# A change to a kernel

A Trainium2 kernel in Tile. Each change is traced through the code before it is run; then its result is given, and at the end why.

## The inputs

The reference program's inputs, by name, type and shape:

~~~text
x: float32 [64, 1024, 14, 14]
L0_conv_w1: float32 [256, 1024, 1, 1]
L0_conv_b1: float32 [256]
L0_conv_g1: float32 [256]
L0_conv_be1: float32 [256]
L0_conv_w2: float32 [256, 256, 3, 3]
L0_conv_b2: float32 [256]
L0_conv_g2: float32 [256]
L0_conv_be2: float32 [256]
L0_conv_w3: float32 [1024, 256, 1, 1]
L0_conv_b3: float32 [1024]
L0_conv_g3: float32 [1024]
L0_conv_be3: float32 [1024]
L0_conv_residual_scale: float32 [1]
L1_conv_w1: float32 [256, 1024, 1, 1]
L1_conv_b1: float32 [256]
L1_conv_g1: float32 [256]
L1_conv_be1: float32 [256]
L1_conv_w2: float32 [256, 256, 3, 3]
L1_conv_b2: float32 [256]
L1_conv_g2: float32 [256]
L1_conv_be2: float32 [256]
L1_conv_w3: float32 [1024, 256, 1, 1]
L1_conv_b3: float32 [1024]
L1_conv_g3: float32 [1024]
L1_conv_be3: float32 [1024]
L1_conv_residual_scale: float32 [1]
~~~

## The kernel

This version passes the check below.

~~~python
from contextlib import ExitStack
import concourse.bass as bass
import concourse.tile as tile
from concourse import mybir
from concourse._compat import with_exitstack
FP = mybir.dt.float32
AF = mybir.ActivationFunctionType
ALU = mybir.AluOpType
P = 128
N, C, H, W = 64, 1024, 14, 14
HW = H * W
M = 256
CS = C // P
MS = M // P
G = 2
T = N // G
PX = G * HW
HP, WP = H + 2, W + 2
TAPS = [(i, j) for i in range(3) for j in range(3)]
EPS = 1e-5
NPAD = 3
B1, G1, BE1, B2, G2, BE2 = (MS * i for i in range(6))
B3, G3, BE3 = (6 * MS + CS * i for i in range(3))
RS = 6 * MS + 3 * CS
NPAR = RS + 1
@with_exitstack
def bottlenecks(ctx: ExitStack, tc: tile.TileContext, x, w1s, w2s, w3s, pars, out):
    nc = tc.nc
    x_t = x.rearrange("(t i) (p s) h w -> t p i (s h w)", i=G, s=CS)
    out_t = out.rearrange("(t i) (p s) h w -> t p i (s h w)", i=G, s=CS)
    keep = ctx.enter_context(tc.tile_pool(name="keep", bufs=1))
    wpool = ctx.enter_context(tc.tile_pool(name="weights", bufs=1))
    xpool = ctx.enter_context(tc.tile_pool(name="x", bufs=4))
    small = ctx.enter_context(tc.tile_pool(name="small", bufs=2))
    psum = ctx.enter_context(tc.tile_pool(name="psum", bufs=8, space=bass.MemoryType.PSUM))
    dram = ctx.enter_context(tc.tile_pool(name="dram", bufs=1, space=bass.MemoryType.DRAM))
    ys = [keep.tile([P, MS, PX], FP, tag=f"y{t}", name=f"y{t}") for t in range(T)]
    pads = [keep.tile([P, MS, G, HP, WP], FP, tag=f"pad{i}", name=f"pad{i}") for i in range(NPAD)]
    mids = [dram.tile([P, G, CS * HW], FP, tag=f"mid{t}", name=f"mid{t}") for t in range(T)]
    def load_w1(b):
        w = wpool.tile([P, CS, MS, P], FP, tag="w1", name=f"w1_{b}")
        nc.scalar.dma_start(out=w, in_=w1s[b])
        return w
    def load_w2(b):
        w = wpool.tile([P, MS, len(TAPS), MS, P], FP, tag="w2", name=f"w2_{b}")
        nc.sync.dma_start(out=w, in_=w2s[b])
        return w
    def load_w3(b):
        w = wpool.tile([P, MS, CS, P], FP, tag="w3", name=f"w3_{b}")
        nc.sync.dma_start(out=w, in_=w3s[b])
        return w
    def load_x(b, t):
        xt = xpool.tile([P, G, CS, HW], FP, tag="x", name=f"x_{b}_{t}")
        nc.sync.dma_start(out=xt.rearrange("p i s f -> p i (s f)"), in_=x_t[t] if b == 0 else mids[t])
        return xt
    def psum_tile():
        return psum.tile([P, PX], FP, tag="ps", name="ps")
    def conv1(xt, t, w1, par, stats):
        for o in range(MS):
            ps = psum_tile()
            for s in range(CS):
                nc.tensor.matmul(
                    ps.rearrange("p (i f) -> p i f", i=G), w1[:, s, o, :], xt[:, :, s, :],
                    start=(s == 0), stop=(s == CS - 1),
                )
            y = ys[t][:, o, :]
            nc.scalar.activation(y, ps, AF.Identity, bias=par[:, B1 + o : B1 + o + 1])
            nc.vector.bn_stats(stats[:, o, t, :], y)
    def conv2(t, w2, par, aff, stats):
        scale, shift = aff
        pad = pads[t % NPAD]
        for s in range(MS):
            nc.scalar.activation(
                pad[:, s, :, 1 : H + 1, 1 : W + 1],
                ys[t][:, s, :].rearrange("p (i h w) -> p i h w", i=G, h=H),
                AF.Relu, bias=shift[:, s : s + 1], scale=scale[:, s : s + 1],
            )
        for o in range(MS):
            ps = psum_tile()
            for s in range(MS):
                for k, (i, j) in enumerate(TAPS):
                    nc.tensor.matmul(
                        ps.rearrange("p (i h w) -> p i h w", i=G, h=H),
                        w2[:, s, k, o, :], pad[:, s, :, i : i + H, j : j + W],
                        start=(s == 0 and k == 0), stop=(s == MS - 1 and k == len(TAPS) - 1),
                    )
            y = ys[t][:, o, :]
            nc.scalar.activation(y, ps, AF.Identity, bias=par[:, B2 + o : B2 + o + 1])
            nc.vector.bn_stats(stats[:, o, t, :], y)
    def conv3(t, o, w3):
        ps = psum_tile()
        for s in range(MS):
            nc.tensor.matmul(ps, w3[:, s, o, :], ys[t][:, s, :], start=(s == 0), stop=(s == MS - 1))
        return ps
    def norm2_conv3_stats(t, w3, aff, stats):
        scale, shift = aff
        for s in range(MS):
            y = ys[t][:, s, :]
            nc.scalar.activation(y, y, AF.Relu, bias=shift[:, s : s + 1], scale=scale[:, s : s + 1])
        for o in range(CS):
            nc.vector.bn_stats(stats[:, o, t, :], conv3(t, o, w3))
    def residual(b, t, w3, aff):
        scale, shift = aff
        xt = load_x(b, t)
        for o in range(CS):
            ps = conv3(t, o, w3)
            v = xt[:, :, o, :]
            nc.vector.scalar_tensor_tensor(
                v, ps.rearrange("p (i f) -> p i f", i=G), scale[:, o : o + 1], v, ALU.mult, ALU.add
            )
            nc.scalar.activation(v, v, AF.Relu, bias=shift[:, o : o + 1])
        to = mids[t] if b == 0 else out_t[t]
        nc.gpsimd.dma_start(out=to, in_=xt.rearrange("p i s f -> p i (s f)"))
        return xt
    def stats_tile(n, name):
        return keep.tile([P, n, T, nc.vector.BN_STATS_DIM], FP, tag=f"stats{n}", name=name)
    def affine(stats, n, par, g, be, conv_bias=None):
        def tl(name):
            return small.tile([P, n], FP, tag=f"{name}{n}", name=name)
        mv = small.tile([P, n, nc.vector.BN_AGGR_DIM], FP, tag=f"mv{n}", name="mv")
        for o in range(n):
            nc.vector.bn_aggr(mv[:, o, :], stats[:, o, :, :].rearrange("p t f -> p (t f)"))
        v, sd, r, q = tl("v"), tl("sd"), tl("r"), tl("q")
        nc.vector.tensor_scalar(v, mv[:, :, 1], EPS, None, ALU.add)
        nc.scalar.activation(sd, v, AF.Sqrt)
        nc.vector.reciprocal(r, sd)
        nc.vector.tensor_mul(q, r, r)
        nc.vector.tensor_mul(q, q, v)
        nc.vector.tensor_scalar(q, q, -0.5, 1.5, ALU.mult, ALU.add)
        nc.vector.tensor_mul(r, r, q)
        scale, shift, off = tl("scale"), tl("shift"), tl("off")
        nc.vector.tensor_mul(scale, r, par[:, g : g + n])
        if conv_bias is None:
            nc.vector.tensor_scalar(off, mv[:, :, 0], -1.0, None, ALU.mult)
        else:
            bias = par[:, conv_bias : conv_bias + n]
            nc.vector.tensor_add(off, mv[:, :, 0], bias)
            nc.vector.tensor_sub(off, bias, off)
        nc.vector.tensor_mul(shift, off, scale)
        nc.vector.tensor_add(shift, shift, par[:, be : be + n])
        return scale, shift
    def softplus(par):
        a = par[:, RS : RS + 1]
        def tl(name):
            return small.tile([P, 1], FP, tag=name, name=name)
        u, w, l, d, z = tl("u"), tl("w"), tl("l"), tl("d"), tl("z")
        nc.vector.tensor_scalar(u, a, -1.0, None, ALU.mult)
        nc.vector.tensor_tensor(u, u, a, ALU.min)
        nc.scalar.activation(u, u, AF.Exp)
        nc.vector.tensor_scalar(w, u, 1.0, None, ALU.add)
        nc.scalar.activation(l, w, AF.Ln)
        nc.vector.tensor_scalar(d, w, 1.0, None, ALU.subtract)
        nc.vector.tensor_scalar(z, d, 0.0, None, ALU.is_equal)
        nc.vector.tensor_add(d, d, z)
        nc.vector.reciprocal(d, d)
        nc.vector.tensor_mul(l, l, d)
        nc.vector.tensor_add(l, l, z)
        nc.vector.tensor_mul(l, l, u)
        sp = tl("sp")
        nc.vector.tensor_scalar(sp, a, 0.0, None, ALU.max)
        nc.vector.tensor_add(sp, sp, l)
        return sp
    w1 = load_w1(0)
    par = []
    for b in range(2):
        p = keep.tile([P, NPAR], FP, tag=f"par{b}", name=f"par{b}")
        nc.scalar.dma_start(out=p, in_=pars[b])
        par.append(p)
    for pad in pads:
        nc.gpsimd.memset(pad, 0.0)
    stats1 = stats_tile(MS, "stats1_0")
    for t in range(T):
        conv1(load_x(0, t), t, w1, par[0], stats1)
        if t == 2:
            w2, w3 = load_w2(0), load_w3(0)
    w1 = load_w1(1)
    for b in range(2):
        pb = par[b]
        sp = softplus(pb)
        aff = affine(stats1, MS, pb, G1, BE1)
        stats2 = stats_tile(MS, f"stats2_{b}")
        for t in range(T):
            conv2(t, w2, pb, aff, stats2)
        aff = affine(stats2, MS, pb, G2, BE2)
        stats3 = stats_tile(CS, f"stats3_{b}")
        for t in range(T):
            norm2_conv3_stats(t, w3, aff, stats3)
        if b == 0:
            w2 = load_w2(1)
        aff = affine(stats3, CS, pb, G3, BE3, conv_bias=B3)
        for a in aff:
            nc.vector.tensor_scalar(a, a, sp, None, ALU.mult)
        if b == 1:
            for t in range(T):
                residual(b, t, w3, aff)
            return
        stats1 = stats_tile(MS, f"stats1_{b + 1}")
        ahead = residual(b, 0, w3, aff)
        for t in range(T):
            xt, ahead = ahead, residual(b, t + 1, w3, aff) if t + 1 < T else None
            conv1(xt, t, w1, par[b + 1], stats1)
        w3 = load_w3(b + 1)
def kernel(**inputs):
    import numpy as np
    import concourse.bacc as bacc
    from concourse.bass_utils import run_bass_kernel_spmd
    def packed(b):
        def get(name):
            return np.asarray(inputs[f"L{b}_conv_{name}"])
        cols = [get(n).reshape(P, MS) for n in ("b1", "g1", "be1", "b2", "g2", "be2")]
        cols += [get(n).reshape(P, CS) for n in ("b3", "g3", "be3")]
        cols.append(np.broadcast_to(get("residual_scale").reshape(1, 1), (P, 1)))
        w1 = get("w1").reshape(P, MS, P, CS).transpose(2, 3, 1, 0)
        w2 = get("w2").reshape(P, MS, P, MS, len(TAPS)).transpose(2, 3, 4, 1, 0)
        w3 = get("w3").reshape(P, CS, P, MS).transpose(2, 3, 1, 0)
        return {f"w1_{b}": w1, f"w2_{b}": w2, f"w3_{b}": w3, f"par_{b}": np.concatenate(cols, axis=1)}
    arrays = {"x": np.asarray(inputs["x"]), **packed(0), **packed(1)}
    arrays = {f"in_{k}": np.ascontiguousarray(v) for k, v in arrays.items()}
    nc = bacc.Bacc("TRN2", target_bir_lowering=False, num_devices=1)
    aps = {
        k: nc.dram_tensor(k, v.shape, mybir.dt.from_np(v.dtype), kind="ExternalInput").ap()
        for k, v in arrays.items()
    }
    out = nc.dram_tensor("out", (N, C, H, W), FP, kind="ExternalOutput").ap()
    with tile.TileContext(nc) as tc:
        bottlenecks(
            tc, aps["in_x"], *([aps[f"in_{w}_{b}"] for b in range(2)] for w in ("w1", "w2", "w3", "par")), out
        )
    r = run_bass_kernel_spmd(nc, [arrays], core_ids=[0])
    return r.results[0]["out"]
~~~

## The check

Each version is built for the chip and then run in the instruction-level simulator with its race detector on. The run must end, and the outputs must be finite and agree with the reference within bounds. A version can fail by a data race, a semaphore race, a deadlock, NaN or inf, wrong values, a read of memory that it has not written, or a refusal by the build. The simulator fills memory that was never written with NaN and refuses most reads of bytes that still belong to an earlier tile. Tile gives a tile its slot at its first write; tiles of one tag take their slots in the order in which the code first writes them, while other ready work may be reordered; a deadlock over slots is found when the kernel is built. The race detector takes semaphore waits and drains, with what follows from them, as order. Queue order serves between TensorE's matmuls and transposes, except in the row-tile case below; on another engine it does not order a compute instruction's write after an earlier compute instruction's read, whatever the distance. It also counts as data races, when nothing orders them, two engines on one PSUM bank and 32-partition quadrant, reads included; two matmuls from different row tiles of one tiling mode into one bank and quadrant; and two Pool instructions in which different Q7 cores both read or both write the same 16 partitions, the cores being counted from each operand's start partition. A wait on an engine's compute instruction covers its earlier compute instructions. Most reads of SBUF or PSUM bytes last written under another tensor's name are refused, padding included.

## Change 1, to the kernel above

~~~diff
--- before.py
+++ after.py
@@ -1,7 +1,7 @@
 from contextlib import ExitStack
 import concourse.bass as bass
 import concourse.tile as tile
-from concourse import mybir
+from concourse import masks, mybir
 from concourse._compat import with_exitstack
 FP = mybir.dt.float32
 AF = mybir.ActivationFunctionType
@@ -18,11 +18,16 @@
 HP, WP = H + 2, W + 2
 TAPS = [(i, j) for i in range(3) for j in range(3)]
 EPS = 1e-5
-NPAD = 3
+NPAD = 2
+NPX = N * HW
+CH = 2
+NT = NPX // (CH * P)
+NZT = 4
 B1, G1, BE1, B2, G2, BE2 = (MS * i for i in range(6))
 B3, G3, BE3 = (6 * MS + CS * i for i in range(3))
 RS = 6 * MS + 3 * CS
 NPAR = RS + 1
+NROW = M
 @with_exitstack
 def bottlenecks(ctx: ExitStack, tc: tile.TileContext, x, w1s, w2s, w3s, pars, out):
     nc = tc.nc
@@ -34,7 +39,10 @@
     small = ctx.enter_context(tc.tile_pool(name="small", bufs=2))
     psum = ctx.enter_context(tc.tile_pool(name="psum", bufs=8, space=bass.MemoryType.PSUM))
     dram = ctx.enter_context(tc.tile_pool(name="dram", bufs=1, space=bass.MemoryType.DRAM))
-    ys = [keep.tile([P, MS, PX], FP, tag=f"y{t}", name=f"y{t}") for t in range(T)]
+    y_all = keep.tile([P, MS, NPX], FP, tag="y", name="y")
+    ys = [y_all[:, :, t * PX : (t + 1) * PX] for t in range(T)]
+    zts = [keep.tile([P, CH, M + 1], FP, tag=f"zt{i}", name=f"zt{i}") for i in range(NZT)]
+    ident = keep.tile([P, P], FP, tag="ident", name="ident")
     pads = [keep.tile([P, MS, G, HP, WP], FP, tag=f"pad{i}", name=f"pad{i}") for i in range(NPAD)]
     mids = [dram.tile([P, G, CS * HW], FP, tag=f"mid{t}", name=f"mid{t}") for t in range(T)]
     def load_w1(b):
@@ -53,8 +61,8 @@
         xt = xpool.tile([P, G, CS, HW], FP, tag="x", name=f"x_{b}_{t}")
         nc.sync.dma_start(out=xt.rearrange("p i s f -> p i (s f)"), in_=x_t[t] if b == 0 else mids[t])
         return xt
-    def psum_tile():
-        return psum.tile([P, PX], FP, tag="ps", name="ps")
+    def psum_tile(n=PX):
+        return psum.tile([P, 512], FP, tag="ps", name="ps")[:, :n]
     def conv1(xt, t, w1, par, stats):
         for o in range(MS):
             ps = psum_tile()
@@ -92,13 +100,79 @@
         for s in range(MS):
             nc.tensor.matmul(ps, w3[:, s, o, :], ys[t][:, s, :], start=(s == 0), stop=(s == MS - 1))
         return ps
-    def norm2_conv3_stats(t, w3, aff, stats):
+    def norm2(t, aff):
         scale, shift = aff
         for s in range(MS):
             y = ys[t][:, s, :]
             nc.scalar.activation(y, y, AF.Relu, bias=shift[:, s : s + 1], scale=scale[:, s : s + 1])
+    def gram(aff, crow):
+        g0 = psum.tile([P, 512], FP, tag="ps", name="g0")[:, : M + 1]
+        g1 = psum.tile([P, 512], FP, tag="ps", name="g1")[:, : P + 1]
+        normed = 0
+        def products(k, zt):
+            for c in range(CH):
+                first, last = k == 0 and c == 0, k == NT - 1 and c == CH - 1
+                nc.tensor.matmul(g0, zt[:, c, 0:P], zt[:, c, :], start=first, stop=last)
+                nc.tensor.matmul(g1, zt[:, c, P:M], zt[:, c, P:], start=first, stop=last)
+        before = None
+        for k in range(NT):
+            while normed * PX < (k + 1) * CH * P:
+                norm2(normed, aff)
+                normed += 1
+            tp = psum_tile(CH * M)
+            for c in range(CH):
+                px = slice((k * CH + c) * P, (k * CH + c + 1) * P)
+                for s in range(MS):
+                    nc.tensor.transpose(tp[:, (c * MS + s) * P : (c * MS + s + 1) * P], y_all[:, s, px], ident)
+            zt = zts[k % NZT]
+            nc.vector.tensor_tensor(
+                zt[:, :, :M], tp.rearrange("p (c m) -> p c m", c=CH),
+                crow[:, None, :].to_broadcast([P, CH, M]), ALU.subtract,
+            )
+            if before is not None:
+                products(*before)
+            before = k, zt
+        products(*before)
+        return g0, g1
+    def conv3_stats(grams, w3, ccol, mv):
+        g0p, g1p = grams
+        g0 = keep.tile([P, M + 1], FP, tag="g0", name="g0")
+        g1 = keep.tile([P, P + 1], FP, tag="g1", name="g1")
+        off = keep.tile([P, P], FP, tag="goff", name="goff")
+        nc.vector.tensor_scalar(g0, g0p, 1.0 / NPX, None, ALU.mult)
+        nc.scalar.activation(g1, g1p, AF.Copy, scale=1.0 / NPX)
+        nc.vector.tensor_scalar(off, g0[:, P:M], 2.0, None, ALU.mult)
+        m = keep.tile([P, MS, 2], FP, tag="zmean", name="zmean")
+        for s, d in ((0, g0[:, M:]), (1, g1[:, P:])):
+            nc.vector.tensor_copy(m[:, s, 1:2], d)
+            nc.vector.tensor_add(m[:, s, 0:1], d, ccol[:, s : s + 1])
+        quad = psum_tile(3 * CS).rearrange("p (o k) -> p o k", k=3)
+        ones = keep.tile([P, 1], FP, tag="ones", name="ones")
+        nc.vector.memset(ones, 1.0)
+        half = CS // 2
+        q = xpool.tile([P, MS, C], FP, tag="x", name="q")
+        for h in range(2):
+            cols = slice(h * half, (h + 1) * half)
+            t0, t1 = psum_tile(half * P), psum_tile(half * P)
+            nc.tensor.matmul(t0, g0[:, 0:P], w3[:, 0, cols, :], start=True, stop=True)
+            nc.tensor.matmul(t1, off, w3[:, 0, cols, :], start=True, stop=False)
+            nc.tensor.matmul(t1, g1[:, 0:P], w3[:, 1, cols, :], start=False, stop=True)
+            for s, t in ((0, t0), (1, t1)):
+                nc.vector.tensor_mul(
+                    q[:, s, h * half * P : (h + 1) * half * P], t, w3[:, s, cols, :].rearrange("p o c -> p (o c)")
+                )
         for o in range(CS):
-            nc.vector.bn_stats(stats[:, o, t, :], conv3(t, o, w3))
+            for s in range(MS):
+                nc.tensor.matmul(quad[:, o, 0:2], w3[:, s, o, :], m[:, s, :], start=(s == 0), stop=(s == MS - 1))
+        for o in range(CS):
+            for s in range(MS):
+                nc.tensor.matmul(quad[:, o, 2:3], q[:, s, o * P : (o + 1) * P], ones, start=(s == 0), stop=(s == MS - 1))
+        r = small.tile([P, CS, 3], FP, tag="quad", name="quad")
+        nc.vector.tensor_copy(r, quad)
+        nc.vector.tensor_copy(mv[:, :, 0], r[:, :, 0])
+        sq = small.tile([P, CS], FP, tag="sq", name="sq")
+        nc.vector.tensor_mul(sq, r[:, :, 1], r[:, :, 1])
+        nc.vector.tensor_sub(mv[:, :, 1], r[:, :, 2], sq)
     def residual(b, t, w3, aff):
         scale, shift = aff
         xt = load_x(b, t)
@@ -114,12 +188,14 @@
         return xt
     def stats_tile(n, name):
         return keep.tile([P, n, T, nc.vector.BN_STATS_DIM], FP, tag=f"stats{n}", name=name)
-    def affine(stats, n, par, g, be, conv_bias=None):
-        def tl(name):
-            return small.tile([P, n], FP, tag=f"{name}{n}", name=name)
+    def aggregate(stats, n):
         mv = small.tile([P, n, nc.vector.BN_AGGR_DIM], FP, tag=f"mv{n}", name="mv")
         for o in range(n):
             nc.vector.bn_aggr(mv[:, o, :], stats[:, o, :, :].rearrange("p t f -> p (t f)"))
+        return mv
+    def affine(mv, n, par, g, be, conv_bias=None):
+        def tl(name):
+            return small.tile([P, n], FP, tag=f"{name}{n}", name=name)
         v, sd, r, q = tl("v"), tl("sd"), tl("r"), tl("q")
         nc.vector.tensor_scalar(v, mv[:, :, 1], EPS, None, ALU.add)
         nc.scalar.activation(sd, v, AF.Sqrt)
@@ -163,11 +239,14 @@
     w1 = load_w1(0)
     par = []
     for b in range(2):
-        p = keep.tile([P, NPAR], FP, tag=f"par{b}", name=f"par{b}")
+        p = keep.tile([P, NPAR + NROW], FP, tag=f"par{b}", name=f"par{b}")
         nc.scalar.dma_start(out=p, in_=pars[b])
         par.append(p)
     for pad in pads:
         nc.gpsimd.memset(pad, 0.0)
+    for zt in zts:
+        nc.gpsimd.memset(zt[:, :, M:], 1.0)
+    masks.make_identity(nc, ident)
     stats1 = stats_tile(MS, "stats1_0")
     for t in range(T):
         conv1(load_x(0, t), t, w1, par[0], stats1)
@@ -177,17 +256,21 @@
     for b in range(2):
         pb = par[b]
         sp = softplus(pb)
-        aff = affine(stats1, MS, pb, G1, BE1)
+        crow = keep.tile([P, M], FP, tag="crow", name="crow")
+        nc.vector.tensor_scalar(crow, pb[:, NPAR:], 0.0, None, ALU.max)
+        ccol = keep.tile([P, MS], FP, tag="ccol", name="ccol")
+        nc.vector.tensor_scalar(ccol, pb[:, BE2 : BE2 + MS], 0.0, None, ALU.max)
+        aff = affine(aggregate(stats1, MS), MS, pb, G1, BE1)
         stats2 = stats_tile(MS, f"stats2_{b}")
         for t in range(T):
             conv2(t, w2, pb, aff, stats2)
-        aff = affine(stats2, MS, pb, G2, BE2)
-        stats3 = stats_tile(CS, f"stats3_{b}")
-        for t in range(T):
-            norm2_conv3_stats(t, w3, aff, stats3)
+        aff = affine(aggregate(stats2, MS), MS, pb, G2, BE2)
+        grams = gram(aff, crow)
         if b == 0:
             w2 = load_w2(1)
-        aff = affine(stats3, CS, pb, G3, BE3, conv_bias=B3)
+        mv3 = small.tile([P, CS, nc.vector.BN_AGGR_DIM], FP, tag="mv3", name="mv3")
+        conv3_stats(grams, w3, ccol, mv3)
+        aff = affine(mv3, CS, pb, G3, BE3, conv_bias=B3)
         for a in aff:
             nc.vector.tensor_scalar(a, a, sp, None, ALU.mult)
         if b == 1:
@@ -210,6 +293,7 @@
         cols = [get(n).reshape(P, MS) for n in ("b1", "g1", "be1", "b2", "g2", "be2")]
         cols += [get(n).reshape(P, CS) for n in ("b3", "g3", "be3")]
         cols.append(np.broadcast_to(get("residual_scale").reshape(1, 1), (P, 1)))
+        cols.append(np.broadcast_to(get("be2").reshape(P, MS).T.reshape(1, M), (P, M)))
         w1 = get("w1").reshape(P, MS, P, CS).transpose(2, 3, 1, 0)
         w2 = get("w2").reshape(P, MS, P, MS, len(TAPS)).transpose(2, 3, 4, 1, 0)
         w3 = get("w3").reshape(P, CS, P, MS).transpose(2, 3, 1, 0)
~~~

### Trace

1. The diff in order.
- Import: `masks` is added.
- Constants: NPAD 3→2; NPX = 64·196 = 12544; CH = 2; NT = 12544/256 = 49; NZT = 4; NROW = 256.
- `ys` become slices of one tile `y_all`. `zts` and `ident` are new in `keep`.
- `psum_tile` allocates a full bank and slices it.
- `norm2_conv3_stats` becomes `norm2`, `gram` and `conv3_stats`, with keep tags g0, g1, goff, zmean and ones, an `x`-tag tile `q`, and small tags quad and sq.
- `affine` splits into `aggregate` and `affine`.
- `par` grows to 293 columns; ones columns and the identity are set up.
- The main loop gains crow, ccol and mv3. The host packs be2 as a row.

2. SBUF bytes per partition, rounded to 32.
- keep, large tiles: y 2·12544·4 = 100352; zt 2·257·4 = 2056→2080, times 4 = 8320; ident 512; pads 2·4096 = 8192; par 1172→1184, times 2 = 2368; stats2 1536. Subtotal 121280.
- keep, small tiles: g0 1056, g1 544, goff 512, zmean 32, ones 32, crow 1024, ccol 32 = 3232. Total 124512.
- weights: 8192+18432+8192 = 34816, giving 159328.
- x: 4·12544 = 50176, giving 209504. `q` needs 8192 and fits its slot.
- small: eight n=2 tags 256, seven n=8 tags 224, mv3 64, quad 96, sq 32, six softplus tags 192 = 864, times 2 = 1728. Total 211232.
- The limit is about 208 KiB = 212992 (Trainium skill, SBUF page). It fits with 1760 bytes left. The margin is narrow but positive.

3. Do the `ys` slices cover the same data? ys[0] is columns 0..391, ys[15] is 5880..6271, ys[31] is 12152..12543. conv1 writes each `ys[t][:, o, :]` before conv2 reads it. conv2 overwrites it after its pad activations have read it. All touch the one tile, so Tile's access history orders them.

4. Does `gram` read only normalised pixels? k=0 needs 256 and normed=1 gives 392. k=1 needs 512, so normed=2 (784). k=24 needs 6400, so normed=17 (6664). k=48 needs 12544, so normed=32 exactly. Every ys[t] is normalised once, and `residual` later needs all of them normalised.

5. PSUM. Each tile is one bank and there are 8 slots. Code order of first writes is tp0, tp1, g0, g1, tp2, ..., tp48. Could g0 and g1, live to the end, block the rest? The slots come from a free pool, and each tp is released after its one DVE read. Six slots remain for at most two or three live tps. tp(k) does not wait on the completion of g0. In `conv3_stats` t0, t1 of both halves and `quad` are five tiles, and g0p and g1p are last read before them. No cycle appears.

6. Accumulation bits. g0 is [128,257] and g1 is [128,129], in separate banks. Each has start only at k=0, c=0 and stop only at k=48, c=1. The transposes go into tp banks, so their clearing cannot touch g0 or g1. Within one tp the four 128-column outputs fill 512 columns. A later one may clear bits but not data (PSUM page), and nothing accumulates there.

7. `zt` contents. The DVE writes columns 0..255 of both c, from one PSUM input and one SBUF input, which is legal. Column 256 is written once by the gpsimd memset `zt[:, :, M:]` and is never overwritten. k=4 reuses zts[0] after the products of k=0, and Tile orders that write after those reads. Every element of `zt[:, c, :]` is therefore written. `ident` is written by `make_identity` before any transpose.

8. Does crow match the transposed layout? tp column (c·MS+s)·128+p holds channel row p of slice s. The row is `be2.reshape(P, MS).T.reshape(1, M)`, with index s·128+p, the same element. `pb[:, NPAR:]` is columns 37..292, and the host packs 12+24+1+256 = 293. ccol takes relu of the same be2 in column form. Both agree.

9. The algebra. With z' = z−c, g0/NPX gives G00, G01 and d0; g1/NPX gives G11 and d1. t0 = G00·w0, and `off` = 2·G01 as stationary gives 2·G10·w0, to which G11·w1 is added. Multiplying by w0 and w1 and summing over partitions with `ones` gives wᵀGw. `quad` column 0 is wᵀ(d+c), the mean; column 1 is wᵀd. The variance column2 − column1² is correct, because the shift drops out. The conv bias b3 is still handled by `conv_bias=B3`. The centring keeps cancellation moderate in fp32.

10. Groups in the `quad` bank. For each o the pair s=0 start, s=1 stop runs without another group's start in between, for 0:2 and again for 2:3. A later start clears bits, but closed groups keep their data. All 24 columns are written before `tensor_copy(r, quad)`. t1's group is off then g1, in its own bank. `q` is written for s=0,1 and h=0,1, 512 columns each, so all 1024 columns that are read exist.

11. Shapes. `w3[:, 0, cols, :]` is [128,4,128] against `t0` [128,512]: equal element counts, contiguous, N=512, exactly one bank. Whether the builder insists on equal rank is not printed. The multiply beside it uses rearranged operands. `crow[:, None, :].to_broadcast` repeats 256 values over two blocks, a legal step-0 read. `nc.scalar.activation(g1, g1p, AF.Copy, scale=...)` reads PSUM and writes SBUF, legal for ScalarE.

12. Reused single-slot tags across b: crow, ccol, g0, g1, goff, zmean and ones of b=1 are first written after all b=0 readers in code order, so each slot wait can be met. Stats of conv1 are aggregated before stats2 takes the slot. With NPAD=2, pads[t % 2] is rewritten after tile t−2's matmuls, and its border stays zero. w3 of b=1 waits for the b=0 residual readers, which do not need it.

13. Weighing. No certain fault was found. The riskiest new access is the 257-column read of `zt`; `nc.gpsimd.memset(zt[:, :, M:], 1.0)` and the DVE write of `:M` close it. What remains is 1760 bytes of SBUF margin and the rank mismatch at the t0 matmul, both build matters. The forecast is a pass.

Verdict before the run: it passes the check (chance of passing: 80 in 100).

### Result

The version passed the check. It also gave the right result on a Trainium2 chip.

## Why change 1 passed

A near version was refused by the build:

~~~text
ValueError: Not enough space for pool "x" with 49 kb per partition, max_allocated=0 in MemoryType.SB. There was 40.25 kb per partition left
  Pool allocated at kernel.py:38
  line 311, in kernel: bottlenecks(
~~~

From that version to this one:

~~~diff
--- before.py
+++ after.py
@@ -19,5 +19,5 @@
 TAPS = [(i, j) for i in range(3) for j in range(3)]
 EPS = 1e-5
-NPAD = 3
+NPAD = 2
 NPX = N * HW
 CH = 2
@@ -151,5 +151,5 @@
         nc.vector.memset(ones, 1.0)
         half = CS // 2
-        ts = []
+        q = xpool.tile([P, MS, C], FP, tag="x", name="q")
         for h in range(2):
             cols = slice(h * half, (h + 1) * half)
@@ -158,8 +158,8 @@
             nc.tensor.matmul(t1, off, w3[:, 0, cols, :], start=True, stop=False)
             nc.tensor.matmul(t1, g1[:, 0:P], w3[:, 1, cols, :], start=False, stop=True)
-            q = keep.tile([P, MS, half * P], FP, tag=f"q{h}", name=f"q{h}")
             for s, t in ((0, t0), (1, t1)):
-                nc.vector.tensor_mul(q[:, s, :], t, w3[:, s, cols, :].rearrange("p o c -> p (o c)"))
-            ts.append(q)
+                nc.vector.tensor_mul(
+                    q[:, s, h * half * P : (h + 1) * half * P], t, w3[:, s, cols, :].rearrange("p o c -> p (o c)")
+                )
         for o in range(CS):
             for s in range(MS):
@@ -167,6 +167,5 @@
         for o in range(CS):
             for s in range(MS):
-                lhs = ts[o // half][:, s, (o % half) * P : (o % half + 1) * P]
-                nc.tensor.matmul(quad[:, o, 2:3], lhs, ones, start=(s == 0), stop=(s == MS - 1))
+                nc.tensor.matmul(quad[:, o, 2:3], q[:, s, o * P : (o + 1) * P], ones, start=(s == 0), stop=(s == MS - 1))
         r = small.tile([P, CS, 3], FP, tag="quad", name="quad")
         nc.vector.tensor_copy(r, quad)
~~~

The tightest place is SBUF. `y_all` takes 100352 bytes per partition, the four `zt` tiles 8320, and `keep` in all 124512. With `weights` at 34816 and four `x` slots of 12544, the sum is 209504; `small` adds 1728.

Two lines keep it inside: `NPAD = 2`, and `q = xpool.tile([P, MS, C], FP, tag="x", name="q")`, whose 8192 bytes fit an existing `x` slot.

The near version had a third pad of 4096 bytes and tags `q0` and `q1` in `keep`, 4096 each. That is 12288 more. Its message asks 49 kb (50176 bytes) for pool "x" and finds 40.25 kb (41216), a shortfall of 8960. Dropping the pad alone frees 4096 and moving `q` alone frees 8192; by count neither suffices (not run). Together they leave 3328 after `x`, enough for `small`.

The rule comes from the message: each pool must fit in what the earlier pools leave. The skill's SBUF page gives about 208 KiB usable.

Sharing the tag is sound: `q` is last read by the `quad[:, o, 2:3]` matmuls, and the residual's `load_x` tiles are first written later in code order. Two pads rotate by `pads[t % NPAD]`, with rewrites ordered by Tile.

The trace in hindsight. The forecast was right, and step 2 decided it: its padded sum of 211232 holds on recount.

Step 2 is false in "It fits with 1760 bytes left". By the same accounting the near version had 136800 + 34816 = 171616 before `x`; adding the 41216 that the message reports gives 212832, not 212992. The margin is therefore 1600; the printed lines do not show where the other 160 go. Step 13 repeats "1760 bytes of SBUF margin".

Step 13 calls the `zt` read the riskiest new access and rightly leaves the SBUF margin among the open matters; it was on space that the near version failed.

The result settles the SBUF margin and step 11's open doubt: the build took the t0 matmul with operands of different rank.

To carry over. When a change adds resident tiles to a nearly full SBUF, add up every pool in padded bytes in allocation order, and check whether a short-lived tile sits in its own tag or borrows the slot of a rotating one. Keep a reserve, since the builder's limit can lie slightly below the nominal figure.
